# A change to a kernel

A Trainium2 kernel in raw Bass. Each change is traced through the code before it is run; then its result is given, and at the end why.

## The inputs

From the reference program:

~~~python
kernel_name = 'mk_dlrm_tower_d1_rec_r8_c48d35'
~~~

The reference program's inputs, by name, type and shape:

~~~text
dense_ctx: float32 [1024, 16]
ids: int32 [1024, 39]
tbl_0: float32 [125000, 16]
tbl_1: float32 [1250, 16]
tbl_2: float32 [1000, 16]
tbl_3: float32 [1250, 16]
tbl_4: float32 [125000, 16]
tbl_5: float32 [12500, 16]
tbl_6: float32 [1250, 16]
tbl_7: float32 [125000, 16]
tbl_8: float32 [1000, 16]
tbl_9: float32 [1250, 16]
tbl_10: float32 [12500, 16]
tbl_11: float32 [1000, 16]
tbl_12: float32 [125000, 16]
tbl_13: float32 [125000, 16]
tbl_14: float32 [1250, 16]
tbl_15: float32 [12500, 16]
tbl_16: float32 [1000, 16]
tbl_17: float32 [125000, 16]
tbl_18: float32 [1250, 16]
tbl_19: float32 [1000, 16]
tbl_20: float32 [12500, 16]
tbl_21: float32 [125000, 16]
tbl_22: float32 [1250, 16]
tbl_23: float32 [1000, 16]
tbl_24: float32 [125000, 16]
tbl_25: float32 [12500, 16]
tbl_26: float32 [1250, 16]
tbl_27: float32 [1250, 16]
tbl_28: float32 [12500, 16]
tbl_29: float32 [12500, 16]
tbl_30: float32 [12500, 16]
tbl_31: float32 [1250, 16]
tbl_32: float32 [1000, 16]
tbl_33: float32 [125000, 16]
tbl_34: float32 [125000, 16]
tbl_35: float32 [125000, 16]
tbl_36: float32 [1250, 16]
tbl_37: float32 [12500, 16]
tbl_38: float32 [125000, 16]
W_top1: float32 [400, 512]
b_top1: float32 [512]
W_top2: float32 [512, 256]
b_top2: float32 [256]
W_top3: float32 [256, 1]
L0_rec_W0: float32 [128, 1521]
L0_rec_b0: float32 [128]
L0_rec_W1: float32 [128, 4992]
L0_rec_b1: float32 [128]
L0_rec_W2: float32 [128, 4992]
L0_rec_b2: float32 [128]
~~~

## The kernel

This version passes the check below.

~~~python
from contextlib import ExitStack
import concourse.bass as bass
from concourse import mybir
F32 = mybir.dt.float32
F32R = mybir.dt.float32r
I32 = mybir.dt.int32
ALU = mybir.AluOpType
ACT = mybir.ActivationFunctionType
AX = mybir.AxisListType
P = 128
B, F, D, H = 1024, 39, 16, 128
N_CIN = 3
DENSE = 16
TOP1, TOP2 = 512, 256
BLOCK_ROWS = 128
BLOCKS = B // BLOCK_ROWS
BLOCK_COLS = BLOCK_ROWS * D
CHUNKS = 4
CHUNK = BLOCK_COLS // CHUNKS
TILES = BLOCK_COLS // P
TPC = TILES // CHUNKS
TILE_ROWS = P // D
COPIES = 3
PAIRS = COPIES * F
UNITS = -(-(F // 2 + 1) // COPIES)
JB = 4
BANKS = -(-F // JB)
T_RING = 5
Z_RING = 4
A_RING = 4
JOIN_AT = (1, 3, 5, 7)
JOINS = len(JOIN_AT)
J1 = F + 1
JPAD = 40
ACT_BANKS = (0, 2, 4, 6, 8)
FIELDS_OF = [min(JB, F - JB * q) for q in range(BANKS)]
DVE_BANKS = tuple(q for q in range(BANKS) if q not in ACT_BANKS)
DVE_UNITS = sum(FIELDS_OF[q] for q in DVE_BANKS)
DVE_ADDS = 4
GP_ADDS = {1: 3, 2: 5, 3: 7}
GP_STEPS = len(GP_ADDS) + 1
DVE_LOW = tuple(range(1, UNITS, 2))
DIAG_RING = 2 * TPC
ETR = 4
Y_AT = [42, 46, 50, 55] + [BANKS * (s + 2) + 4 for s in range(4, TILES)]
L2_FROM, L2_SLOTS, L2_EACH = 19, 20, 2
SLOTS = TILES * BANKS
CHUNK_SLOTS = TPC * BANKS
STEP = 5
Z_AT, Z_HI_AT, Z_LO_AT, SUM_AT = -8, -5, -4, 4
X0_TURN_AT, X0_T_AT, X1_HI_AT, X1_LO_AT = 6, 8, 35, 36
TURN_AT = [2 * CHUNK_SLOTS + x for x in (13, 17, 21, 25)]
GATHER_FROM, GATHER_STEP = 3 * CHUNK_SLOTS - 8, 3
GATHERS_FIRST = -(-(SLOTS - GATHER_FROM) // GATHER_STEP)
def dve_units_before(q):
    return sum(FIELDS_OF[x] for x in DVE_BANKS if x < q)
def low_part_count(chunk, t):
    return (UNITS // 2 if t in DVE_LOW else UNITS - UNITS // 2) * chunk + t // 2 + 1
def act_banks_before(q):
    return sum(1 for x in ACT_BANKS if x < q)
def cin_tower(nc, ids, dense_t, w0_fwd, w0_rev, w1, w2, b0, b1_rows, b2, ident, mask,
              w_top1, w_top1_dense, b_top1, w_top2, b_top2, w_top3, out, tables):
    with ExitStack() as ctx:
        def sb(name, shape, dt=F32):
            return ctx.enter_context(nc.sbuf_tensor(name, shape, dt))
        def bank(name):
            return ctx.enter_context(nc.psum_tensor(name, [P, 512], F32))
        def sem(name):
            return ctx.enter_context(nc.semaphore(name))
        w1_hi = sb("w1_hi", [P, F * H], F32R)
        w1_lo = sb("w1_lo", [P, F * H], F32R)
        w2_sb = sb("w2_sb", [P, F, H])
        w0_hi = sb("w0_hi", [PAIRS, UNITS, H], F32R)
        w0_lo = sb("w0_lo", [PAIRS, UNITS, H], F32R)
        ident_sb = sb("ident_sb", [P, P])
        b0_sb = sb("b0_sb", [P, 1])
        b1_sb = sb("b1_sb", [P, H])
        b2_sb = sb("b2_sb", [P, 1])
        b0_d = sb("b0_d", [P, 1])
        b2_d = sb("b2_d", [P, 1])
        wt1_dense = sb("wt1_dense", [DENSE, TOP1])
        wt3 = sb("wt3", [P, TOP2 // P])
        bt1 = sb("bt1", [P, TOP1 // P])
        bt2 = sb("bt2", [P, TOP2 // P])
        ids_cur = sb("ids_cur", [P, F], I32)
        emb = sb("emb", [P, F * D])
        x0 = sb("x0", [2 * F, BLOCK_COLS])
        x0_copies = sb("x0_copies", [PAIRS, 2, CHUNK])
        x0_shifted = sb("x0_shifted", [PAIRS, A_RING, CHUNK])
        x0_t = sb("x0_t", [P, TILES, JPAD])
        z = sb("z", [PAIRS, Z_RING, CHUNK])
        z_hi = sb("z_hi", [PAIRS, Z_RING, CHUNK], F32R)
        z_lo = sb("z_lo", [PAIRS, Z_RING, CHUNK], F32R)
        x1_hi = sb("x1_hi", [P, BLOCK_COLS], F32R)
        x1_lo = sb("x1_lo", [P, BLOCK_COLS], F32R)
        prod = sb("prod", [P, 2, len(ACT_BANKS), JB * H])
        gp_sum = sb("gp_sum", [P, 2, 2, H])
        dve_sum = sb("dve_sum", [P, 2, 2, H])
        x2 = sb("x2", [P, 4, H])
        x0_diag = sb("x0_diag", [P, DIAG_RING, TILE_ROWS, JPAD])
        y_sb = sb("y_sb", [P, JPAD, BLOCK_ROWS])
        feat = sb("feat", [P, N_CIN, B])
        dense = x0_shifted[0:DENSE, 0:B // CHUNK, :].rearrange("p a n -> p (a n)")
        even = prod[:, 0].rearrange("p a n -> p (a n)")
        wt1 = even[:, 0:N_CIN * TOP1].rearrange("p (n m) -> p n m", n=N_CIN)
        wt2 = even[:, N_CIN * TOP1:N_CIN * TOP1 + TOP1 // P * TOP2].rearrange("p (n m) -> p n m", n=TOP1 // P)
        w2_flat = w2_sb[:, :, :].rearrange("p j h -> p (j h)")
        h1 = w2_flat[:, 0:4 * 512].rearrange("p (m n) -> p m n", m=TOP1 // P)
        h2 = w2_flat[:, 4 * 512:6 * 512].rearrange("p (m n) -> p m n", m=TOP2 // P)
        y_out = w2_flat[0:1, 6 * 512:6 * 512 + B]
        w1_raw = y_sb[:, 0:F, :].rearrange("p j h -> p (j h)")
        raw = prod[:, :, :, :].rearrange("p a b c -> p (a b c)")
        n_w0 = UNITS * H
        w0_fwd_raw = raw[0:PAIRS, 0:n_w0]
        w0_rev_raw = raw[0:PAIRS, n_w0:2 * n_w0]
        ps_t = [bank(f"ps_t{i}") for i in range(T_RING)]
        ps_turn = bank("ps_turn")
        ps_x1 = bank("ps_x1")
        ps_y = bank("ps_y")
        consts_in = sem("consts_in")
        mask_in = sem("mask_in")
        w0_in = sem("w0_in")
        w1_in = sem("w1_in")
        w2_in = sem("w2_in")
        top_in = sem("top_in")
        ids_in = sem("ids_in")
        emb_in = sem("emb_in")
        out_done = sem("out_done")
        w0_folded = sem("w0_folded")
        w0_split = sem("w0_split")
        w1_hi_set = sem("w1_hi_set")
        w1_split = sem("w1_split")
        bias_scaled = sem("bias_scaled")
        emb_turned = sem("emb_turned")
        x0_set = sem("x0_set")
        x0_twice = sem("x0_twice")
        copies_in = [sem(f"copies_in{i}") for i in range(2)]
        shifted_in = [sem(f"shifted_in{i}") for i in range(A_RING)]
        x0_turned = sem("x0_turned")
        x0_t_set = sem("x0_t_set")
        z_set = sem("z_set")
        z_hi_set = sem("z_hi_set")
        z_lo_gp = sem("z_lo_gp")
        z_lo_dve = sem("z_lo_dve")
        z_used = sem("z_used")
        x1_hi_set = sem("x1_hi_set")
        x1_done = sem("x1_done")
        bank_done = sem("bank_done")
        dve_steps = sem("dve_steps")
        act_scaled = sem("act_scaled")
        gp_steps = sem("gp_steps")
        joined = sem("joined")
        diag_in = [sem(f"diag_in{i}") for i in range(2)]
        y_done = sem("y_done")
        y_set = sem("y_set")
        l2_done = sem("l2_done")
        l1_feat_set = sem("l1_feat_set")
        l2_feat_set = sem("l2_feat_set")
        feat0_done = sem("feat0_done")
        top_mm = sem("top_mm")
        top_act = sem("top_act")
        block = ctx.enter_context(nc.Block())
        def z_lo_set(t):
            return z_lo_dve if t in DVE_LOW else z_lo_gp
        def ring_before(chunk, t):
            return (chunk, t - Z_RING) if t >= Z_RING else (chunk - 1, t - Z_RING + UNITS)
        def position(s, q):
            return s * BANKS + q
        def layer0_at(p):
            c, u = p // CHUNK_SLOTS + 1, p % CHUNK_SLOTS
            return [(c // CHUNKS, c % CHUNKS, u), ((c + 1) // CHUNKS, (c + 1) % CHUNKS, u - CHUNK_SLOTS)]
        def layer0_first():
            return [x for u in range(-CHUNK_SLOTS, CHUNK_SLOTS) for x in ((0, u), (1, u - CHUNK_SLOTS))]
        @block.sync
        def _(sp):
            sp.dma_start(ids_cur[:, :], ids[0]).then_inc(ids_in, 16)
            sp.dma_start(ident_sb[:, :], ident).then_inc(consts_in, 16)
            for i in range(DIAG_RING):
                sp.dma_start(x0_diag[:, i], mask).then_inc(mask_in, 16)
            sp.dma_start(b0_sb[:, :], b0).then_inc(consts_in, 16)
            sp.dma_start(b1_sb[:, :], b1_rows).then_inc(consts_in, 16)
            sp.dma_start(b2_sb[:, :], b2).then_inc(consts_in, 16)
            sp.dma_start(w0_fwd_raw, w0_fwd).then_inc(w0_in, 16)
            sp.dma_start(w0_rev_raw, w0_rev).then_inc(w0_in, 16)
            sp.dma_start(w1_raw, w1).then_inc(w1_in, 16)
            sp.dma_start(w2_sb[:, :, :], w2).then_inc(w2_in, 16)
            for t, d in ((wt1_dense[:, :], w_top1_dense), (bt1[:, :], b_top1), (bt2[:, :], b_top2),
                         (wt3[:, :], w_top3)):
                sp.dma_start(t, d).then_inc(top_in, 16)
            def next_ids(k):
                sp.wait_ge(emb_in, 16 * F * k)
                src = ids[k] if isinstance(k, int) else ids[bass.ds(k, 1)].rearrange("a p f -> (a p) f")
                sp.dma_start(ids_cur[:, :], src).then_inc(ids_in, 16)
            def diagonal(k, c):
                chunk = CHUNKS * k + c
                sp.wait_ge(x0_t_set, chunk + 1)
                sp.nop(nofuse=True)
                if not (isinstance(chunk, int) and chunk < 2):
                    sp.wait_ge(y_done, TPC * (chunk - 1))
                for r in range(TILE_ROWS):
                    rows = slice(D * r, D * r + D)
                    sp.dma_start(x0_diag[rows, TPC * (c % 2):TPC * (c % 2 + 1), r, 0:F],
                                 x0_t[rows, TPC * c:TPC * (c + 1), 0:F]).then_inc(diag_in[c % 2], 16)
            def shift(k, c, t):
                n = UNITS * (CHUNKS * k + c) + t
                place = (UNITS * c + t) % A_RING
                if not (isinstance(n, int) and n < A_RING):
                    sp.wait_ge(z_set, n - A_RING + 1)
                for g in range(COPIES):
                    by = min(COPIES * t + g, F // 2)
                    sp.dma_start(x0_shifted[F * g:F * (g + 1), place, :],
                                 x0[by:by + F, CHUNK * c:CHUNK * (c + 1)]).then_inc(shifted_in[place], 16)
            def chunk_inputs(k, c):
                chunk = CHUNKS * k + c
                if c == 0:
                    sp.wait_ge(x0_set, ETR * (k + 1))
                    sp.dma_start(x0[F:2 * F, :], x0[0:F, :]).then_inc(x0_twice, 16)
                if not (isinstance(chunk, int) and chunk < 2):
                    sp.wait_ge(x0_turned, chunk - 1)
                    sp.nop(nofuse=True)
                    sp.wait_ge(z_set, UNITS * (chunk - 1))
                for g in range(COPIES):
                    sp.dma_start(x0_copies[F * g:F * (g + 1), c % 2, :],
                                 x0[0:F, CHUNK * c:CHUNK * (c + 1)]).then_inc(copies_in[c % 2], 16)
                if c == 0:
                    sp.wait_ge(x0_twice, 16 * (k + 1))
                    sp.nop(nofuse=True)
                for t in range(UNITS):
                    shift(k, c, t)
                diagonal(k, c)
            next_ids(1)
            sp.wait_ge(mask_in, 16 * DIAG_RING)
            for c in range(CHUNKS):
                chunk_inputs(0, c)
            next_ids(2)
            chunk_inputs(1, 0)
            with sp.Fori(1, BLOCKS - 2) as k:
                for c in range(1, CHUNKS):
                    chunk_inputs(k, c)
                next_ids(k + 2)
                chunk_inputs(k + 1, 0)
            for c in range(1, CHUNKS):
                chunk_inputs(BLOCKS - 2, c)
            for c in range(CHUNKS):
                chunk_inputs(BLOCKS - 1, c)
            sp.wait_ge(z_set, UNITS * CHUNKS * BLOCKS)
            sp.dma_start(dense, dense_t).then_inc(top_in, 16)
            sp.wait_ge(joined, JOINS * (TILES * BLOCKS - 1))
            sp.dma_start(wt1, w_top1).then_inc(top_in, 16)
            sp.dma_start(wt2, w_top2).then_inc(top_in, 16)
            sp.wait_ge(top_act, 2 * 7)
            sp.dma_start(out.rearrange("b a -> a b"), y_out[:, :]).then_inc(out_done, 16)
            sp.wait_ge(out_done, 16)
        @block.gpsimd
        def _(gp):
            def gather(f):
                gp.indirect_dma_start(emb[:, D * f:D * f + D], None, tables[f],
                                      bass.IndirectOffsetOnAxis(ap=ids_cur[:, f:f + 1], axis=0)).then_inc(emb_in, 16)
            def layer0(k, c, u):
                t, r = divmod(u - Z_LO_AT, STEP)
                if r == 0 and 0 <= t < UNITS and t not in DVE_LOW:
                    n = (k * CHUNKS + c) * UNITS + t
                    b = (c * UNITS + t) % Z_RING
                    gp.wait_ge(z_hi_set, n + 1)
                    if not (isinstance(n, int) and n < Z_RING):
                        gp.wait_ge(z_used, n - Z_RING + 1)
                    gp.tensor_tensor(z_lo[:, b, :], z[:, b, :], z_hi[:, b, :].bitcast(F32),
                                     ALU.subtract).then_inc(z_lo_gp, 1)
            def add(k, s, n, early):
                g = TILES * k + s
                pair = prod[:, s % 2]
                x = list(GP_ADDS).index(n)
                if x > 0:
                    gp.wait_ge(gp_steps, GP_STEPS * g + x)
                gp.wait_ge(act_scaled, len(ACT_BANKS) * g + n + 1)
                gp.tensor_tensor(pair[:, 0, :], pair[:, 0, :], pair[:, n, :], ALU.add).then_inc(gp_steps, 1)
                if x == len(GP_ADDS) - 1:
                    gp.wait_ge(gp_steps, GP_STEPS * g + x + 1)
                    if not (early and s < 2):
                        gp.wait_ge(joined, JOINS * (g - 1))
                    gp.tensor_tensor(gp_sum[:, s % 2].rearrange("p a h -> p (a h)"), pair[:, 0, 0:2 * H],
                                     pair[:, 0, 2 * H:4 * H], ALU.add).then_inc(gp_steps, 1)
            def block_of(k, first, prepares, gathers):
                for p in range(SLOTS):
                    s, q = divmod(p, BANKS)
                    for n, at in GP_ADDS.items():
                        if q == at % BANKS and not (first and p < at):
                            add(k, s - at // BANKS, n, first)
                    for ahead, c, u in layer0_at(p):
                        if ahead == 0 or prepares:
                            layer0(k + ahead, c, u)
                    f, r = divmod(p - GATHER_FROM, GATHER_STEP)
                    if gathers and r == 0 and f >= 0:
                        if f == 0:
                            gp.wait_ge(emb_turned, ETR * (k + 2))
                            gp.wait_ge(ids_in, 16 * (k + 3))
                            gp.nop(nofuse=True)
                        gather(f)
                    f, r = divmod(p, GATHER_STEP)
                    if prepares and r == 0 and f + GATHERS_FIRST < F:
                        if f == 0:
                            gp.nop(nofuse=True)
                        gather(f + GATHERS_FIRST)
            gp.wait_ge(ids_in, 16)
            for f in range(F):
                gather(f)
            for c, u in layer0_first():
                layer0(0, c, u)
            gp.wait_ge(emb_turned, ETR)
            gp.wait_ge(ids_in, 16 * 2)
            for f in range(GATHERS_FIRST):
                gather(f)
            block_of(0, True, True, True)
            with gp.Fori(1, BLOCKS - 2) as k:
                block_of(k, False, True, True)
            block_of(BLOCKS - 2, False, True, False)
            block_of(BLOCKS - 1, False, False, False)
            for n, at in GP_ADDS.items():
                if at >= BANKS:
                    add(BLOCKS - 1, TILES - 1, n, False)
        @block.scalar
        def _(act):
            def turned(k, r):
                if r == 0 and not (isinstance(k, int) and k == 0):
                    act.wait_ge(copies_in[1], 16 * COPIES * (CHUNKS // 2) * k)
                    for place in range(A_RING):
                        act.wait_ge(shifted_in[place], 16 * COPIES * (UNITS * CHUNKS // A_RING) * k)
                act.wait_ge(emb_turned, ETR * k + r + 1)
                act.activation(
                    x0[0:F, :].rearrange("p (b d) -> p d b", d=D)[:, 4 * r:4 * r + 4, :],
                    ps_turn[0:F, :].rearrange("p (d b) -> p d b", d=4), ACT.Copy).then_inc(x0_set, 1)
            def layer0(k, c, u):
                chunk = CHUNKS * k + c
                cols = slice(c * CHUNK, (c + 1) * CHUNK)
                known = isinstance(chunk, int)
                if u == X0_T_AT:
                    act.wait_ge(x0_turned, chunk + 1)
                    if not (known and chunk < CHUNKS):
                        act.wait_ge(dve_steps, DVE_UNITS * TPC * (chunk - CHUNKS + 1))
                        act.wait_ge(diag_in[c % 2], 16 * TILE_ROWS * (2 * k + c // 2 - 1))
                    act.activation(
                        x0_t[:, TPC * c:TPC * (c + 1), 0:F],
                        ps_turn[:, :].rearrange("p (t j) -> p t j", t=TPC)[:, :, 0:F],
                        ACT.Copy).then_inc(x0_t_set, 1)
                t, r = divmod(u - Z_HI_AT, STEP)
                if r == 0 and 0 <= t < UNITS:
                    n = UNITS * chunk + t
                    b = (c * UNITS + t) % Z_RING
                    act.wait_ge(z_set, n + 1)
                    if not (known and n < Z_RING):
                        act.wait_ge(z_used, n - Z_RING + 1)
                        was, tw = ring_before(chunk, t)
                        act.wait_ge(z_lo_set(tw), low_part_count(was, tw))
                    act.activation(z_hi[:, b, :], z[:, b, :], ACT.Copy).then_inc(z_hi_set, 1)
                if u == X1_HI_AT:
                    act.wait_ge(z_used, UNITS * (chunk + 1))
                    if not (known and chunk < CHUNKS):
                        act.wait_ge(bank_done, BANKS * TPC * (chunk - CHUNKS + 1))
                    act.activation(x1_hi[:, cols], ps_x1[:, :], ACT.Identity,
                                   bias=b0_sb[:, 0:1]).then_inc(x1_hi_set, 1)
            def store_y(k, s):
                act.wait_ge(y_done, TILES * k + s + 1)
                act.activation(y_sb[:, :, TILE_ROWS * s:TILE_ROWS * (s + 1)],
                               ps_y[:, 0:TILE_ROWS * JPAD].rearrange("p (b j) -> p j b", j=JPAD),
                               ACT.Copy).then_inc(y_set, 1)
            def cin_features(k):
                act.wait_ge(l2_done, k + 1)
                act.activation(feat[:, 1, bass.ds(BLOCK_ROWS * k, BLOCK_ROWS)], y_sb[:, F, :],
                               ACT.Copy).then_inc(l1_feat_set, 1)
                act.activation(feat[:, 2, bass.ds(BLOCK_ROWS * k, BLOCK_ROWS)], ps_y[:, 0:BLOCK_ROWS],
                               ACT.Identity, bias=b2_d[:, 0:1]).then_inc(l2_feat_set, 1)
            def block_of(k, first, prepares):
                for p in range(SLOTS):
                    s, q = divmod(p, BANKS)
                    g = TILES * k + s
                    if q in ACT_BANKS:
                        n = ACT_BANKS.index(q)
                        if n == 0 and (s >= 2 or not first):
                            act.wait_ge(gp_steps, GP_STEPS * (g - 1))
                        if n == DVE_ADDS and (s >= 2 or not first):
                            act.wait_ge(joined, JOINS * (g - 2) + 2)
                        act.wait_ge(bank_done, BANKS * g + q + 1)
                        for x in range(JB):
                            j = JB * q + x
                            ins = act.activation(prod[:, s % 2, n, H * x:H * (x + 1)],
                                                 ps_t[(BANKS * s + q) % T_RING][:, H * x:H * (x + 1)],
                                                 ACT.Copy, scale=x0_t[:, s, j:j + 1])
                        ins.then_inc(act_scaled, 1)
                    if p - 1 + SLOTS in Y_AT and not first:
                        store_y(k - 1, Y_AT.index(p - 1 + SLOTS))
                    if p == L2_FROM + L2_SLOTS and not first:
                        cin_features(k - 1)
                    if p - 1 in Y_AT:
                        if p - 1 == Y_AT[0] and not first:
                            act.wait_ge(l1_feat_set, k)
                        store_y(k, Y_AT.index(p - 1))
                    for ahead, c, u in layer0_at(p):
                        if ahead == 0 or prepares:
                            layer0(k + ahead, c, u)
                    if prepares and p - 2 in TURN_AT:
                        turned(k + 1, TURN_AT.index(p - 2))
            act.wait_ge(w0_in, 16 * 2)
            act.wait_ge(w0_folded, 1)
            act.activation(w0_hi[:, :, :].rearrange("p t h -> p (t h)"), w0_fwd_raw, ACT.Copy).then_inc(w0_split, 1)
            act.wait_ge(consts_in, 16 * 4)
            act.activation(b0_d[:, :], b0_sb[:, :], ACT.Copy, scale=float(D)).then_inc(bias_scaled, 1)
            act.activation(b2_d[:, :], b2_sb[:, :], ACT.Copy, scale=float(D)).then_inc(bias_scaled, 1)
            act.wait_ge(w1_in, 16)
            act.activation(w1_hi[:, :], w1_raw, ACT.Copy).then_inc(w1_hi_set, 1)
            act.wait_ge(bias_scaled, 2)
            for r in range(ETR):
                turned(0, r)
            for c, u in layer0_first():
                layer0(0, c, u)
            act.wait_ge(w1_split, 1)
            act.wait_ge(w0_split, 2)
            block_of(0, True, True)
            with act.Fori(1, BLOCKS - 1) as k:
                block_of(k, False, True)
            block_of(BLOCKS - 1, False, False)
            for s in range(TILES):
                if Y_AT[s] >= SLOTS:
                    store_y(BLOCKS - 1, s)
            cin_features(BLOCKS - 1)
            for half in range(2):
                for m in range(TOP1 // P):
                    act.wait_ge(top_mm, 7 * half + m + 1)
                    if m == 0 and half == 1:
                        act.wait_ge(top_mm, 6)
                    act.activation(h1[:, m, :], ps_t[m][:, :], ACT.Relu, bias=bt1[:, m:m + 1]).then_inc(top_act, 1)
                for m in range(TOP2 // P):
                    act.wait_ge(top_mm, 7 * half + 5 + m)
                    act.activation(h2[:, m, :], (ps_turn, ps_x1)[m][:, :], ACT.Relu,
                                   bias=bt2[:, m:m + 1]).then_inc(top_act, 1)
                act.wait_ge(top_mm, 7 * half + 7)
                act.activation(y_out[:, 512 * half:512 * half + 512], ps_y[0:1, :], ACT.Copy).then_inc(top_act, 1)
        @block.vector
        def _(dve):
            def layer0(k, c, u):
                chunk = CHUNKS * k + c
                cols = slice(c * CHUNK, (c + 1) * CHUNK)
                known = isinstance(chunk, int)
                t, r = divmod(u - Z_AT, STEP)
                if r == 0 and 0 <= t < UNITS:
                    n = UNITS * chunk + t
                    b = (c * UNITS + t) % Z_RING
                    if t == 0:
                        dve.wait_ge(copies_in[c % 2], 16 * COPIES * (2 * k + c // 2 + 1))
                    if not (known and n < Z_RING):
                        was, tw = ring_before(chunk, t)
                        dve.wait_ge(z_lo_set(tw), low_part_count(was, tw))
                    place = (UNITS * c + t) % A_RING
                    fills = UNITS * CHUNKS // A_RING * k + (UNITS * c + t) // A_RING + 1
                    dve.wait_ge(shifted_in[place], 16 * COPIES * fills)
                    dve.tensor_tensor(z[:, b, :], x0_shifted[:, place, :], x0_copies[:, c % 2, :],
                                      ALU.mult).then_inc(z_set, 1)
                t, r = divmod(u - Z_LO_AT, STEP)
                if r == 0 and t in DVE_LOW:
                    n = UNITS * chunk + t
                    b = (c * UNITS + t) % Z_RING
                    dve.wait_ge(z_hi_set, n + 1)
                    if not (known and n < Z_RING):
                        dve.wait_ge(z_used, n - Z_RING + 1)
                    dve.tensor_tensor(z_lo[:, b, :], z[:, b, :], z_hi[:, b, :].bitcast(F32),
                                      ALU.subtract).then_inc(z_lo_dve, 1)
                if u == X1_LO_AT:
                    dve.wait_ge(x1_hi_set, chunk + 1)
                    dve.scalar_tensor_tensor(x1_lo[:, cols], ps_x1[:, :], b0_sb[:, 0:1], x1_hi[:, cols].bitcast(F32),
                                             ALU.add, ALU.subtract).then_inc(x1_done, 1)
                    dve.tensor_reduce(feat[:, 0, bass.ds(BLOCK_ROWS * k + CHUNK // D * c, CHUNK // D)],
                                      ps_x1[:, :].rearrange("p (b d) -> p b d", d=D), AX.X,
                                      ALU.add).then_inc(x1_done, 1)
            def join(k, s, step, early):
                g = TILES * k + s
                mine = dve_sum[:, s % 2].rearrange("p a h -> p (a h)")
                if step == 0:
                    dve.wait_ge(dve_steps, DVE_UNITS * (g + 1))
                    dve.wait_ge(act_scaled, len(ACT_BANKS) * g + DVE_ADDS + 1)
                else:
                    dve.wait_ge(joined, JOINS * g + step)
                if step < 2:
                    dve.tensor_tensor(mine, mine, prod[:, s % 2, DVE_ADDS, 2 * H * step:2 * H * (step + 1)],
                                      ALU.add).then_inc(joined, 1)
                elif step == 2:
                    dve.wait_ge(gp_steps, GP_STEPS * (g + 1))
                    dve.tensor_tensor(mine, mine, gp_sum[:, s % 2].rearrange("p a h -> p (a h)"),
                                      ALU.add).then_inc(joined, 1)
                else:
                    if not early:
                        dve.wait_ge(y_done, g - 3)
                    dve.tensor_tensor(x2[:, s % 4, :], dve_sum[:, s % 2, 0, :], dve_sum[:, s % 2, 1, :],
                                      ALU.add).then_inc(joined, 1)
            def block_of(k, first, prepares):
                for p in range(SLOTS):
                    s, q = divmod(p, BANKS)
                    g = TILES * k + s
                    if q in DVE_BANKS:
                        if q == DVE_BANKS[0] and s % TPC == 0:
                            dve.wait_ge(x0_t_set, CHUNKS * k + s // TPC + 1)
                        for x in range(FIELDS_OF[q]):
                            n = dve_units_before(q) + x
                            j = JB * q + x
                            mine = dve_sum[:, s % 2, n % 2, :]
                            t_j = ps_t[(BANKS * s + q) % T_RING][:, H * x:H * (x + 1)]
                            if n >= 2:
                                dve.wait_ge(dve_steps, DVE_UNITS * g + n - 1)
                            elif n == 0 and (s >= 2 or not first):
                                dve.wait_ge(joined, JOINS * (g - 1))
                            if x == 0:
                                dve.wait_ge(bank_done, BANKS * g + q + 1)
                            if n == 1:
                                dve.tensor_scalar(mine, t_j, x0_t[:, s, j:j + 1], None, ALU.mult).then_inc(dve_steps, 1)
                            else:
                                dve.scalar_tensor_tensor(mine, t_j, x0_t[:, s, j:j + 1], b1_sb[:, :] if n == 0 else mine,
                                                         ALU.mult, ALU.add).then_inc(dve_steps, 1)
                    if q in JOIN_AT and s > 0:
                        join(k, s - 1, JOIN_AT.index(q), first and s - 1 < 4)
                    if q in JOIN_AT and s == 0 and not first:
                        join(k - 1, TILES - 1, JOIN_AT.index(q), False)
                    for ahead, c, u in layer0_at(p):
                        if ahead == 0 or prepares:
                            layer0(k + ahead, c, u)
            dve.wait_ge(w0_in, 16 * 2)
            dve.tensor_tensor(w0_fwd_raw, w0_fwd_raw, w0_rev_raw, ALU.add).then_inc(w0_folded, 1)
            dve.wait_ge(w0_split, 1)
            dve.tensor_tensor(w0_lo[:, :, :].rearrange("p t h -> p (t h)"), w0_fwd_raw,
                              w0_hi[:, :, :].rearrange("p t h -> p (t h)").bitcast(F32),
                              ALU.subtract).then_inc(w0_split, 1)
            dve.wait_ge(w1_hi_set, 1)
            dve.tensor_tensor(w1_lo[:, :], w1_raw, w1_hi[:, :].bitcast(F32), ALU.subtract).then_inc(w1_split, 1)
            dve.wait_ge(consts_in, 16 * 4)
            for c, u in layer0_first():
                layer0(0, c, u)
            block_of(0, True, True)
            with dve.Fori(1, BLOCKS - 1) as k:
                block_of(k, False, True)
            block_of(BLOCKS - 1, False, False)
            for step in range(JOINS):
                join(BLOCKS - 1, TILES - 1, step, False)
            dve.wait_ge(x1_done, 2 * CHUNKS * BLOCKS)
            dve.wait_ge(bias_scaled, 2)
            dve.tensor_scalar(feat[:, 0, :], feat[:, 0, :], b0_d[:, 0:1], None, ALU.add).then_inc(feat0_done, 1)
        @block.tensor
        def _(pe):
            def turn(k, r):
                if r == 0:
                    if not (isinstance(k, int) and k == 0):
                        pe.wait_ge(x0_t_set, CHUNKS * k)
                    pe.wait_ge(emb_in, 16 * F * (k + 1))
                else:
                    pe.wait_ge(x0_set, ETR * k + r)
                pe.nop(nofuse=True)
                for x in range(4):
                    ins = pe.transpose(ps_turn[0:F, BLOCK_ROWS * x:BLOCK_ROWS * (x + 1)],
                                       emb[:, :].rearrange("p (j d) -> p d j", d=D)[:, 4 * r + x, :],
                                       ident_sb[:, :])
                ins.then_inc(emb_turned, 1)
            def layer0(k, c, u):
                chunk = CHUNKS * k + c
                known = isinstance(chunk, int)
                if u == X0_TURN_AT:
                    if c == 0:
                        pe.wait_ge(x0_set, ETR * (k + 1))
                    else:
                        pe.wait_ge(x0_t_set, chunk)
                    pe.wait_ge(copies_in[c % 2], 16 * COPIES * (2 * k + c // 2 + 1))
                    for t in range(TPC):
                        ins = pe.transpose(ps_turn[:, P * t:P * t + PAIRS], x0_copies[:, c % 2, P * t:P * (t + 1)],
                                           ident_sb[0:PAIRS, 0:PAIRS])
                    ins.then_inc(x0_turned, 1)
                t, r = divmod(u - SUM_AT, STEP)
                if r == 0 and 0 <= t < UNITS:
                    n = UNITS * chunk + t
                    b = (c * UNITS + t) % Z_RING
                    if t == 0 and not (known and chunk == 0):
                        pe.wait_ge(x1_done, 2 * chunk)
                    pe.wait_ge(z_lo_set(t), low_part_count(chunk, t))
                    pe.matmul(ps_x1[:, :], w0_hi[:, t, :], z_hi[:, b, :], start=(t == 0), stop=False)
                    pe.matmul(ps_x1[:, :], w0_lo[:, t, :], z_hi[:, b, :], start=False, stop=False)
                    pe.matmul(ps_x1[:, :], w0_hi[:, t, :], z_lo[:, b, :], start=False,
                              stop=(t == UNITS - 1)).then_inc(z_used, 1)
            def sum_over_d(k, s):
                g = TILES * k + s
                c = s // TPC
                if s % TPC == 0:
                    pe.wait_ge(diag_in[c % 2], 16 * TILE_ROWS * (2 * k + c // 2 + 1))
                if s > 0:
                    pe.wait_ge(y_set, g)
                elif not (isinstance(k, int) and k == 0):
                    pe.wait_ge(l2_feat_set, k)
                pe.wait_ge(joined, JOINS * (g + 1))
                pe.matmul(ps_y[:, 0:TILE_ROWS * JPAD], x2[:, s % 4, :],
                          x0_diag[:, s % DIAG_RING].rearrange("p b j -> p (b j)"), start=True, stop=True).then_inc(y_done, 1)
            def layer2(k, j):
                if j == 0:
                    pe.wait_ge(y_set, TILES * (k + 1))
                ins = pe.matmul(ps_y[:, 0:BLOCK_ROWS], w2_sb[:, j, :], y_sb[:, j, :], start=(j == 0), stop=(j == F - 1))
                if j == F - 1:
                    ins.then_inc(l2_done, 1)
            def block_of(k, first, prepares):
                for p in range(SLOTS):
                    s, q = divmod(p, BANKS)
                    g = TILES * k + s
                    if q == 0 and s % TPC == 0:
                        pe.wait_ge(x1_done, 2 * (CHUNKS * k + s // TPC) + 1)
                    if not (first and p < T_RING):
                        so, qo = divmod(p - T_RING, BANKS)
                        go = TILES * k + so
                        if qo in ACT_BANKS:
                            pe.wait_ge(act_scaled, len(ACT_BANKS) * go + act_banks_before(qo) + 1)
                        else:
                            pe.wait_ge(dve_steps, DVE_UNITS * go + dve_units_before(qo + 1))
                    w = FIELDS_OF[q] * H
                    ps = ps_t[p % T_RING][:, 0:w]
                    cols = slice(P * s, P * (s + 1))
                    js = slice(JB * H * q, JB * H * q + w)
                    pe.matmul(ps, x1_hi[:, cols], w1_hi[:, js], start=True, stop=False)
                    pe.matmul(ps, x1_hi[:, cols], w1_lo[:, js], start=False, stop=False)
                    pe.matmul(ps, x1_lo[:, cols], w1_hi[:, js], start=False, stop=True).then_inc(bank_done, 1)
                    if p + SLOTS in Y_AT and not first:
                        sum_over_d(k - 1, Y_AT.index(p + SLOTS))
                    if p in Y_AT:
                        sum_over_d(k, Y_AT.index(p))
                    if not first and L2_FROM <= p < L2_FROM + L2_SLOTS:
                        for j in range(L2_EACH * (p - L2_FROM), min(F, L2_EACH * (p - L2_FROM + 1))):
                            layer2(k - 1, j)
                    for ahead, c, u in layer0_at(p):
                        if ahead == 0 or prepares:
                            layer0(k + ahead, c, u)
                    if prepares and p in TURN_AT:
                        turn(k + 1, TURN_AT.index(p))
            pe.wait_ge(consts_in, 16 * 4)
            for r in range(ETR):
                turn(0, r)
            pe.wait_ge(w0_split, 2)
            for c, u in layer0_first():
                layer0(0, c, u)
            pe.wait_ge(w1_split, 1)
            block_of(0, True, True)
            pe.wait_ge(w2_in, 16)
            with pe.Fori(1, BLOCKS - 1) as k:
                block_of(k, False, True)
            block_of(BLOCKS - 1, False, False)
            for s in range(TILES):
                if Y_AT[s] >= SLOTS:
                    sum_over_d(BLOCKS - 1, s)
            for j in range(F):
                layer2(BLOCKS - 1, j)
            pe.wait_ge(top_in, 16 * 7)
            pe.wait_ge(feat0_done, 1)
            pe.wait_ge(l2_feat_set, BLOCKS)
            for half in range(2):
                rows = slice(512 * half, 512 * half + 512)
                for m in range(TOP1 // P):
                    if half == 0:
                        pe.wait_ge(dve_steps, DVE_UNITS * TILES * BLOCKS)
                        pe.wait_ge(act_scaled, len(ACT_BANKS) * TILES * BLOCKS)
                    else:
                        pe.wait_ge(top_act, m + 1)
                    for n in range(N_CIN):
                        pe.matmul(ps_t[m][:, :], wt1[:, n, P * m:P * (m + 1)], feat[:, n, rows], start=(n == 0), stop=False)
                    pe.matmul(ps_t[m][:, :], wt1_dense[:, P * m:P * (m + 1)], dense[:, rows], start=False,
                              stop=True).then_inc(top_mm, 1)
                for m in range(TOP2 // P):
                    pe.wait_ge(top_act, 7 * half + TOP1 // P)
                    for n in range(TOP1 // P):
                        ins = pe.matmul((ps_turn, ps_x1)[m][:, :], wt2[:, n, P * m:P * (m + 1)], h1[:, n, :],
                                        start=(n == 0), stop=(n == TOP1 // P - 1))
                    ins.then_inc(top_mm, 1)
                pe.wait_ge(top_act, 7 * half + 6)
                for n in range(TOP2 // P):
                    ins = pe.matmul(ps_y[0:1, :], wt3[:, n:n + 1], h2[:, n, :], start=(n == 0), stop=(n == TOP2 // P - 1))
                ins.then_inc(top_mm, 1)
def _pair_layout(w, reverse):
    import numpy as np
    o = np.zeros((COPIES, F, UNITS, H), w.dtype)
    j = np.arange(F)
    for t in range(UNITS):
        for g in range(COPIES):
            s = COPIES * t + g
            if s > F // 2 or (reverse and s == 0):
                continue
            k = (j + s) % F
            o[g, :, t, :] = (w[:, k, j] if reverse else w[:, j, k]).T
    return o.reshape(PAIRS, UNITS * H)
def kernel(**inputs):
    import numpy as np
    import concourse.bacc as _bacc
    from concourse import mybir as _mybir
    from concourse.bass_utils import run_bass_kernel_spmd as _run
    a = {n: np.asarray(v) for n, v in inputs.items()}
    mask = np.zeros((P, TILE_ROWS, JPAD), np.float32)
    for p in range(P):
        mask[p, p // D, F] = 1.0
    arrays = {
        "ids": a["ids"].reshape(BLOCKS, BLOCK_ROWS, F),
        "dense_t": a["dense_ctx"].T,
        "w0_fwd": _pair_layout(a["L0_rec_W0"].reshape(H, F, F), False),
        "w0_rev": _pair_layout(a["L0_rec_W0"].reshape(H, F, F), True),
        "w1": a["L0_rec_W1"].reshape(H, F, H).transpose(2, 1, 0).reshape(H, F * H),
        "w2": a["L0_rec_W2"].reshape(H, F, H).transpose(2, 1, 0),
        "b0": a["L0_rec_b0"].reshape(H, 1),
        "b1_rows": np.broadcast_to(a["L0_rec_b1"], (P, H)),
        "b2": a["L0_rec_b2"].reshape(H, 1),
        "ident": np.eye(P, dtype=np.float32),
        "mask": mask,
        "w_top1": a["W_top1"][:N_CIN * H].reshape(N_CIN, H, TOP1).transpose(1, 0, 2),
        "w_top1_dense": a["W_top1"][N_CIN * H:],
        "b_top1": a["b_top1"].reshape(TOP1 // P, P).T,
        "w_top2": a["W_top2"].reshape(TOP1 // P, P, TOP2).transpose(1, 0, 2),
        "b_top2": a["b_top2"].reshape(TOP2 // P, P).T,
        "w_top3": a["W_top3"].reshape(TOP2 // P, P).T,
    }
    for f in range(F):
        arrays[f"tbl_{f}"] = a[f"tbl_{f}"]
    nc = _bacc.Bacc("TRN2", target_bir_lowering=False, num_devices=1)
    args, maps = {}, {}
    for n, v in arrays.items():
        v = np.ascontiguousarray(v)
        maps[f"in_{n}"] = v
        args[n] = nc.dram_tensor(f"in_{n}", v.shape, _mybir.dt.from_np(v.dtype), kind="ExternalInput").ap()
    tables = [args.pop(f"tbl_{f}") for f in range(F)]
    out = nc.dram_tensor("out_0", (B, 1), _mybir.dt.float32, kind="ExternalOutput").ap()
    cin_tower(nc, **args, out=out, tables=tables)
    return _run(nc, [maps], core_ids=[0]).results[0]["out_0"]
~~~

## The check

Each version is built for the chip and then run in the instruction-level simulator with its race detector on. The run must end, and the outputs must be finite and agree with the reference within bounds. A version can fail by a data race, a semaphore race, a deadlock, NaN or inf, wrong values, a read of memory that it has not written, or a refusal by the build. The simulator fills memory that was never written with NaN and refuses most reads of bytes that still belong to an earlier tile.

## Change 1, to the kernel above

~~~diff
--- before.py
+++ after.py
@@ -48,8 +48,8 @@
 CHUNK_SLOTS = TPC * BANKS
 STEP = 5
 Z_AT, Z_HI_AT, Z_LO_AT, SUM_AT = -8, -5, -4, 4
-X0_TURN_AT, X0_T_AT, X1_HI_AT, X1_LO_AT = 6, 8, 35, 36
-TURN_AT = [2 * CHUNK_SLOTS + x for x in (13, 17, 21, 25)]
+X0_TURN_AT, X0_T_AT, X1_HI_AT, X1_LO_AT = 1, 3, 35, 36
+TURN_AT = [2 * CHUNK_SLOTS + x for x in (7, 11, 15, 19)]
 GATHER_FROM, GATHER_STEP = 3 * CHUNK_SLOTS - 8, 3
 GATHERS_FIRST = -(-(SLOTS - GATHER_FROM) // GATHER_STEP)
 def dve_units_before(q):
~~~

### Trace

1. The diff is one hunk with two constant lines.
 - `X0_TURN_AT, X0_T_AT` go from 6, 8 to 1, 3. This moves the PE transpose of `x0_copies` into `ps_turn` and the ScalarE copy into `x0_t` (`x0_turned`, `x0_t_set`).
 - `TURN_AT` offsets go from 13, 17, 21, 25 to 7, 11, 15, 19. This moves `turn` (emb to `ps_turn`, `emb_turned`) and `turned` (`ps_turn` to `x0`, `x0_set`).

2. Numbers: TPC=4, BANKS=10, CHUNK_SLOTS=40, SLOTS=160, UNITS=7. In block k, chunk c (1..4, with 4 meaning next block's 0) reaches u at p=40(c-1)+u. The x0 transposes now sit at p=1, 41, 81, 121 and their copies at 3, 43, 83, 123. `TURN_AT` is 87, 91, 95, 99, with `turned` at 89, 93, 97, 101.

3. Is `ps_turn` still used in one order by both engines? The sequence is chunk 3 (81/83), four turns (87..101), next chunk 0 (121/123), next block's chunk 1 (1/3).
 - `turn` r=0 waits `x0_t_set` >= 4(k+1), which is chunk 3's copy at 83.
 - r=1..3 wait `x0_set` >= 4(k+1)+r.
 - Chunk 0 waits `x0_set` >= 4(k+2), and chunk c waits `x0_t_set` >= chunk.
 Each write follows the prior read's semaphore, so no bank collision arises. Placing the turns before 81 would have broken the sequence; 87 does not.

4. `x0` is overwritten earlier, at p=89. Can a DMA still read it? `turned` r=0 waits `copies_in[1]` >= 96(k+1) and every `shifted_in[place]` >= 48*7*(k+1), the full block totals. Chunk 2's copies signal `copies_in[0]`, which is not waited on directly. Chunk 3's shift t=6 waits `z_set` >= n-3, and DVE waited `copies_in[0]` before chunk 2's z. The `x0_twice` DMA was waited on by sync before any shift. The reads are therefore finished.

5. Does that wait now close a cycle? The last shift of chunk 3 needs z of t=2, at DVE slot 80-8+10=82. Sync must first pass `diagonal(k, 2)`, which needs `y_done` >= 4(4k+1), produced at PE slot 55. `diagonal(k, 3)`, which needs slot 94's sum, comes after the shifts. DVE through slot 82 needs `x1_hi_set` from slot 75 and the tile-6 join at 77, with `y_done` from slot 55. Nothing needs ScalarE past 89, so there is no cycle.

6. PE at 87 needs `emb_in` >= 624(k+2). Gathers for that block end at GpSimd slot 66 (f=22, field 38). GpSimd up to 66 waits on `z_hi_set`, `z_used`, `act_scaled` and `joined` from earlier or nearby slots. New gathers start at 112 after `emb_turned` >= 4(k+2), reached at PE slot 99, so `emb` is protected. Their ids need `next_ids(k+2)`, behind slot 94's `y_done`; this too precedes 112.

7. PE at u=1 waits `copies_in[c % 2]`. DVE already needs the same fill at u=-8. For next block's chunk 0, sync passes `diagonal(k, 3)` with `y_done` from slot 94, `x0_set` from 101 and `x0_turned` >= 4k+3 (chunk 2, slot 41). None lies beyond 121. For chunk 1 at p=1, `diagonal(k, 0)` needs `y_done` >= 16k-4, tile 11 at slot 134 of the previous block. This closes.

8. `x0_t` is overwritten five slots earlier. At p=123, tiles 0..3 were last used before p=40. `dve_steps` >= DVE_UNITS*4*(chunk-3) covers DVE, and ScalarE's own reads, more than 80 slots back, are covered by its `gp_steps` waits, since GpSimd's adds waited `act_scaled`. The `diag_in` threshold 128(2k+c//2-1) equals the fills through chunk n-4. Chunk n-2's fill cannot be mixed in: sync holds it for `y_done` >= 4(n-3), whose sums already waited on chunk n-4's fill.

9. ScalarE reads `x0_t` as scale from p=40c, and a same-engine write-then-read needs a real wait. At p=40c-5 it waits `z_set` of chunk c+1, which needs copies that sync issues only after `diagonal` waits `x0_t_set` >= chunk+1. That closes through completion semaphores and does not use the moved constant.

10. Start and end: `layer0_first` reaches chunk 0's u=1 after `x0_set` >= 4, and u=3 after `x0_turned` >= 1. Chunk 1 stops at u=-1 there and gets u=1 at block 0's p=1. The last block has `prepares` false, so no turn and no chunk 4 occurs, and every count balances. `x0_copies` refill still waits `x0_turned` >= chunk-1 and the z reads.

11. No fault was found. The riskiest access is the earlier overwrite of `x0` at slot 89, closed by the `shifted_in` wait with total 48*7*(k+1). The forecast is a pass.

Verdict before the run: it passes the check (chance of passing: 95 in 100).

### Result

The version passed the check.

## Why change 1 passed

A near version deadlocked:

~~~text
DeadlockException: Deadlock detected!
simulate(): machine quiescent with 14 timeline(s) still parked — deadlock:
  Core 0: PE waits for ACT, ACT waits for PE.
  The program has branches, so an instruction said to be still to come may never run.
  Core 0: PE is stuck at I-9825 (EventSemaphore, just before kernel.py:554): x0_t_set (Sem124) is 3 and must be >= 4. ACT I-3047 (Activation, kernel.py:341) would add 1, but comes 4 instructions after I-3042, where ACT is stuck; 8 more instructions would add to it.
  Core 0: ACT is stuck at I-3042
~~~

From that version to this one:

~~~diff
--- before.py
+++ after.py
@@ -49,5 +49,5 @@
 STEP = 5
 Z_AT, Z_HI_AT, Z_LO_AT, SUM_AT = -8, -5, -4, 4
-X0_TURN_AT, X0_T_AT, X1_HI_AT, X1_LO_AT = 6, 8, 35, 36
+X0_TURN_AT, X0_T_AT, X1_HI_AT, X1_LO_AT = 1, 3, 35, 36
 TURN_AT = [2 * CHUNK_SLOTS + x for x in (7, 11, 15, 19)]
 GATHER_FROM, GATHER_STEP = 3 * CHUNK_SLOTS - 8, 3
~~~

The change is easiest to break where `turn(k + 1, 0)` moves close to chunk 3's copy into `x0_t`. PE at slot 87 waits `pe.wait_ge(x0_t_set, CHUNKS * k)`, with the next block's k. In block 0 that means 4, chunk 3's copy.

In this version PE transposes chunk 3 at slot 81 and ScalarE copies it at slot 83. Before that copy, ScalarE needs banks only up to position 82, all issued before PE waits at 87. The line `X0_TURN_AT, X0_T_AT, X1_HI_AT, X1_LO_AT = 1, 3, 35, 36` keeps this right.

The near version has 6 and 8 there with the same `TURN_AT`. PE transposes at 86 and waits at 87, but the copy sits at ScalarE slot 88. Slot 88 has q=8, an entry of `ACT_BANKS`, so `act.wait_ge(bank_done, BANKS * g + q + 1)` needs 89. PE has issued only 88 banks, and bank 88 follows the blocked turn.

The message fits: `x0_t_set` is 3 and must be >= 4, and the Activation that would add 1 comes 4 instructions after where ACT is stuck. The stuck ACT wait is likely that `bank_done` wait, since the message does not name its semaphore. The rule comes from the code and the message: a wait at one slot must not need, through the producer's own waits, a later slot of the engine that waits.

The trace in hindsight. The forecast was right. Steps 2 and 3 gave the slots (81/83, then 87) and the waits, but tested only buffer order. The near version keeps that order too (86, 87) and deadlocks, so ScalarE's bank waits before the copy had to be checked. Step 11 named `x0` at 89 as riskiest instead.

Step 5, "with `y_done` from slot 55": the tile-6 join needs 16k+3, from slot 50; `diagonal(k, 2)` needs 55.

Step 9, "At p=40c-5 it waits `z_set` of chunk c+1": false for chunk 3 of the last block, where `prepares` is false and slot 115 makes no such call. The printed chain does not cover that read at slot 120.

The pass settles the absence of a deadlock in the simulator; the slot-120 ordering on the chip is not run.

To carry over. When slot constants of two engines move in a software-pipelined schedule, list for each wait the producer's slot and every wait the producer must pass first, its own bank waits included. Correct buffer order alone does not exclude a cycle.
